# A change to a kernel

A Trainium2 kernel in raw Bass. Each change is traced through the code before it is run; then its result is given, and at the end why.

## The inputs

From the reference program:

~~~python
kernel_name = 'mk_cond_seq_d2_seqx_r8_4e81e3'
~~~

The reference program's inputs, by name, type and shape:

~~~text
x: float32 [2, 512, 144]
cond_1152: float32 [2, 144]
L0_cond_w_adaln: float32 [144, 864]
L0_cond_b_adaln: float32 [864]
L0_cond_w_qkv: float32 [144, 432]
L0_cond_b_qkv: float32 [432]
L0_cond_w_proj: float32 [144, 144]
L0_cond_b_proj: float32 [144]
L0_cond_w_gate: float32 [144, 4]
L0_cond_w1: float32 [4, 144, 576]
L0_cond_b1: float32 [4, 576]
L0_cond_w2: float32 [4, 576, 144]
L0_cond_b2: float32 [4, 144]
L1_cond_w_qkv: float32 [144, 432]
L1_cond_b_qkv: float32 [432]
L1_cond_w_proj: float32 [144, 144]
L1_cond_b_proj: float32 [144]
L1_cond_w_fc1: float32 [144, 576]
L1_cond_b_fc1: float32 [576]
L1_cond_w_fc2: float32 [576, 144]
L1_cond_b_fc2: float32 [144]
L1_cond_w_ada: float32 [144, 864]
L1_cond_b_ada: float32 [864]
~~~

## The kernel

This version passes the check below. Parts that the changes do not touch are left out, as marked.

~~~python
from contextlib import ExitStack
import concourse.bass as bass
from concourse import mybir
F32 = mybir.dt.float32
BF16 = mybir.dt.bfloat16
I32 = mybir.dt.int32
ALU = mybir.AluOpType
ACT = mybir.ActivationFunctionType
AX = mybir.AxisListType
P = 128
B, N, C = 2, 512, 144
NT = N // P
NH, HD = 16, 9
CR = C - P
E, HID = 4, 4 * C
CH = E * HID // P
E2 = E // 2
CHH = CH // 2
CH1 = -(-HID // P)
QKV = 3 + NT // 2
L = 2
EPS = 1e-6
SCALE = HD ** -0.5
PARTS = 3
PAIRS = PARTS * PARTS * HD
MROW = PAIRS
MPARTS = 2
SROWS = MROW + MPARTS
G = 4
HG = NH // G
UNIT_LEAD = 6
OW = 32
STACK = {0: ((0, 2), (16, 1), (32, 0)), 1: ((49, 1), (65, 0)), 2: ((82, 0),)}
BIAS_ROWS = (48, 81, 98)
ROWS = 99
MASK1, MASK2 = 49, 82
WCOLS = {}
_at = 0
for _name, _n in (("qkv0", 3 * C), ("proj0", C), ("gate", E), ("w1", E * HID),
                  ("qkv1", 3 * C), ("proj1", C), ("fc1", HID)):
    WCOLS[_name] = (_at, _n)
    _at += _n
WN = _at
def schedule():
    s = [("ada", 0, 0), ("ln", 0, 0), ("ada", 0, 1), ("ada", 0, 2), ("turn", 0, 0, "a"), ("ada", 1, 0),
         ("ln", 0, 1), ("qkv", 0, 0, 0, QKV), ("ada", 1, 1), ("ada", 1, 2), ("turn", 0, 1, "a"), ("qkv", 0, 1, 0, QKV)]
    s += [("max", 0, u) for u in range(UNIT_LEAD)]
    for l in range(L):
        n0 = B * l
        after = {(4, 3): [("osplit", l, 0)], (5, 0): [("turn", l, 0, "a")], (5, 2): [("proj", l, 0), ("ln", l, 2)],
                 (7, 0): [("turn", l, 0, "b")]}
        if l == 0:
            after[7, 1] = [("gate", 0)]
        else:
            after[0, 3] = [("turn", l, 1, "a")]
            after[1, 0] = [("qkv", l, 1, 0, 1)]
            after[1, 1] = [("qkv", l, 1, 1, 2)]
            after[1, 2] = [("qkv", l, 1, 2, 3)]
            after[1, 3] = [("qkv", l, 1, 3, QKV)]
        for g in range(B * HG):
            for k in range(NT):
                s += [("slot", n0, g, k)] + after.get((g, k), [])
        s += [("tail", n0, 0), ("tail", n0, 1), ("tail", n0, 2), ("osplit", l, 1)]
        if l == 0:
            s += [("fc1", 0, 0, 0, CHH), ("turn", 0, 1, "a"), ("fc2", 0, 0, 0, 2), ("proj", 0, 1), ("ln", 0, 3),
                  ("fc2", 0, 0, 2, NT), ("fc1", 0, 1, 0, CHH), ("turn", 0, 1, "b"), ("fc2", 0, 1, 0, 2),
                  ("gate", 1), ("fc2", 0, 1, 2, NT)]
            s += [("ln", 1, 0), ("fc1", 1, 0, 0, CHH), ("turn", 1, 0, "a"), ("fc2", 1, 0, 0, 2),
                  ("qkv", 1, 0, 0, QKV), ("fc2", 1, 0, 2, NT), ("fc1", 1, 1, 0, 5), ("max", B, 0),
                  ("fc1", 1, 1, 5, 7), ("max", B, 1), ("fc1", 1, 1, 7, CHH)]
            for j in range(NT):
                s += [("max", B, 2 + j), ("fc2", 1, 1, j, j + 1)]
            s += [("ln", 1, 1)]
        else:
            s += [("mlp1", 0, 0, 0, 1), ("turn", 1, 1, "a"), ("proj", 1, 1), ("ln", 1, 3), ("mlp1", 0, 0, 1, CH1),
                  ("mlp2", 0), ("turn", 1, 1, "b"), ("mlp1", 1, 0, 0, CH1), ("mlp2", 1)]
    return s
SCHED = schedule()
LATE0, LATE1 = 10, 6
PIECES = (((0, G), (G, 2 * G), (2 * G, NH)), tuple((h, h + G) for h in range(0, NH, G)))
PIECES_AT = (((0, 1), (0, 3), (1, 1), (1, 3)), ((2, 0), (2, 1), (2, 3), (3, 1)))
def pieces_after(stage):
    if stage[0] == "qkv" and stage[2] == 0 and stage[4] == QKV:
        return [(B * stage[1], piece) for piece in range(len(PIECES[0]))]
    if stage[0] == "slot" and stage[2:] in PIECES_AT[stage[1] // B]:
        return [(stage[1] + 1, PIECES_AT[stage[1] // B].index(stage[2:]))]
    return []
def unit_of(stage):
    u = stage[2] if stage[0] == "max" else NT * stage[2] + stage[3] + UNIT_LEAD if stage[0] == "slot" else None
    return u if u is not None and u < B * NH else None
def tiles_of(stage):
    return stage[3:5] if stage[0] == "max" and len(stage) > 3 else (0, NT)
def turns_pair(stage):
    if stage[0] not in ("max", "slot") or tiles_of(stage)[1] < NT:
        return None
    u = stage[2] if stage[0] == "max" else NT * stage[2] + stage[3] + UNIT_LEAD
    return (NH * stage[1] + u) // 2 - 1 if u % 2 == 0 and 2 <= u <= B * NH else None
def m_landed(pair):
    return (pair % 4, 16 * (pair // 4 + 1)) if 2 * pair < NH else (pair % 4, 16 * ((pair - NH // 2) // 4 + 1))
def finishes(stage):
    if stage[0] == "slot" and stage[2]:
        return stage[2] - 1, stage[3]
    if stage[0] == "tail":
        return B * HG - 1, stage[2]
    return None, None
def banks_used(stage):
    kind, s, t = stage[0], 0, 0
    if kind == "ada":
        t = B if stage[1:] == (0, 0) else 1
    elif kind == "turn":
        t = 2
    elif kind == "qkv":
        t = stage[4] - stage[3]
    elif kind == "proj":
        s = NT // 2
    elif kind == "gate":
        s = 1
    elif kind in ("fc1", "mlp1"):
        t = stage[4] - stage[3]
    elif kind == "fc2":
        s = E2 * (stage[4] - stage[3])
    elif kind == "mlp2":
        s = NT
    if kind == "slot":
        t += G
    u = unit_of(stage)
    if u is not None:
        s += tiles_of(stage)[1] - tiles_of(stage)[0]
    if turns_pair(stage) is not None:
        t += 1
    if finishes(stage)[1] == 2:
        s += 1
    return s, t
S_AT, T_AT = [0], [0]
# ... lines 135 to 138 left out
WHERE = {}
for _i, _stage in enumerate(SCHED):
    WHERE[_stage] = _i
PAIR_STAGE = [i for i, stage in enumerate(SCHED) if turns_pair(stage) is not None]
def pair_turned(pair):
    return T_AT[PAIR_STAGE[pair] + 1]
def tile_used(i):
    _, l, b, buf = SCHED[i]
    if buf == "b":
        return max(j for j, s in enumerate(SCHED)
                   if j > i and (s[:2] == ("fc1" if l == 0 else "mlp1", b)))
    first = min(j for j, s in enumerate(SCHED) if j > i and s[0] in ("qkv", "proj"))
    return max(j for j, s in enumerate(SCHED) if s[:3] == SCHED[first][:3])
BACK_STAGE = [i for i, stage in enumerate(SCHED) if finishes(stage)[1] == 2]
def turned_back(gn):
    return S_AT[BACK_STAGE[gn] + 1]
def scores_ended(n):
    n0, b = n - n % B, n % B
    return T_AT[WHERE[("slot", n0, HG * (b + 1) - 1, NT - 1)]] + G
def hidden_parts(e):
    lo, parts = (e % E2) * HID, []
    while lo < (e % E2 + 1) * HID:
        hi = min((lo // P + 1) * P, (e % E2 + 1) * HID)
        parts.append((lo // P, lo % P, lo % P + hi - lo))
        lo = hi
    return parts
def added_before(i):
    same = [j for j in range(i) if SCHED[j][0] == "fc2" and SCHED[j][1] == SCHED[i][1] and
            SCHED[j][3] < SCHED[i][4] and SCHED[i][3] < SCHED[j][4]]
    return same[-1] + 1 if same else i
def turned_at(i):
    kind, b = SCHED[i][0], SCHED[i][2 if SCHED[i][0] in ("qkv", "proj") else 1]
    buf = "a" if kind in ("qkv", "proj") else "b"
    return T_AT[max(j for j in range(i) if SCHED[j][0] == "turn" and SCHED[j][2:] == (b, buf)) + 1]
def hidden_made(i, c):
    for j in range(i - 1, -1, -1):
        if SCHED[j][0] in ("fc1", "mlp1") and SCHED[j][3] <= c < SCHED[j][4]:
            return T_AT[j] + c - SCHED[j][3] + 1
def build(nc, t, out):
    ctx = ExitStack()
    with ctx:
        def sb(name, shape, dt=F32):
            return ctx.enter_context(nc.sbuf_tensor(name, shape, dt))
        def sem(name):
            return ctx.enter_context(nc.semaphore(name))
        banks = [ctx.enter_context(nc.psum_tensor(f"bank{i}", [P, 512], F32)) for i in range(8)]
        S_BANKS, T_BANKS, O_BANKS = banks[0:3], banks[3:6], banks[6:8]
        NS, NTB = len(S_BANKS), len(T_BANKS)
        qk_dram = nc.dram_tensor("qk_parts", (B * L, 2, PARTS, HD * NH, N), BF16, kind="Internal").ap()
        mod_dram = nc.dram_tensor("modulation", (L, 3, B, 2, C), F32, kind="Internal").ap()
# ... lines 189 to 193 left out
        before = sb("before", [P, E, E])
        wqkv = [sb(f"wqkv{l}", [P, 3 * C]) for l in range(L)]
# ... lines 196 to 203 left out
        wstk = sb("wstk", [ROWS, WN], BF16)
# ... lines 205 to 214 left out
        mod = [sb(f"mod{l}", [P, B, 6, C]) for l in range(L)]
        x = sb("x", [P, B, NT, C])
        hN = sb("hN", [P, NT, C])
        stN = sb("stN", [P, NT, 100], BF16)
        rest = sb("rest", [P, NT, CR])
        oN = [sb(f"oN{b}", [P, NT, C]) for b in range(B)]
        hT = {"a": [sb("hTa", [P, N])] * B, "b": [sb(f"hTb{b}", [P, N]) for b in range(B)]}
        hS = {"a": [sb("hSa", [ROWS, N], BF16)] * B, "b": [sb(f"hSb{b}", [ROWS, N], BF16) for b in range(B)]}
        Qs = [sb(f"Qs{b}", [P, NH, N], BF16) for b in range(B)]
        Ks = [sb(f"Ks{b}", [P, NH, N], BF16) for b in range(B)]
        Va = [sb(f"Va{b}", [P, NT, NH, OW]) for b in range(B)]
        prob = sb("prob", [P, 2 * G * N])
        probs = prob[:, :].rearrange("p (k g n) -> p k g n", k=2, g=G)
        oT = sb("oT", [P, 2, N])
        nmax = sb("nmax", [P, 2, 2 * NT])
        mpart = sb("mpart", [P, 2, MPARTS, 2 * NT], BF16)
        mT = sb("mT", [MPARTS * 2 * NT, 2, P], BF16)
        rec = sb("rec", [P, NT, G])
        big = sb("big", [P, CHH * N])
        hmid = big[:, :].rearrange("p (c n) -> p c n", n=N)
        wraw = big[0:ROWS, 0:WN]
# ... lines 236 to 259 left out
        ld_c = sem("ld_c")
        ld_ada = [sem(f"ld_ada{l}") for l in range(L)]
        ld_qkv = sem("ld_qkv")
        ld_raw = [sem("ld_raw0"), sem("ld_raw1")]
        ld_w = [sem(f"ld_w{l}") for l in range(L)]
        c_ready = sem("c_ready")
        ones_ready = sem("ones_ready")
        ones_in = sem("ones_in")
        v_ready = [sem(f"v_ready{b}") for b in range(B)]
        s_full, s_free = sem("s_full"), sem("s_free")
        t_full, t_free = sem("t_full"), sem("t_free")
        silu_exp = sem("silu_exp")
        silu_done = sem("silu_done")
# ... lines 273 to 284 left out
        m_in = [sem(f"m_in{i}") for i in range(4)]
# ... lines 286 to 296 left out
        def _(sp):
            def row(v):
                return v.rearrange("(a n) -> a n", a=1)
# ... lines 300 to 328 left out
            for i, stage in enumerate(SCHED):
# ... lines 330 to 341 left out
                for n, piece in pieces_after(stage):
                    b, parts = n % B, qk_dram[n]
                    sp.wait_ge(qk_out[n], 4 * 16)
                    if n >= B:
                        sp.wait_ge(t_full, scores_ended(n - B))
                    lo, hi = PIECES[b][piece]
                    cols, done = slice(lo * N, hi * N), qk_in[n][piece]
                    src = parts[1].rearrange("j (d h) n -> d j (h n)", h=NH)[:, :, cols]
                    for i_ in range(PARTS):
                        r = HD * PARTS * i_
                        sp.dma_start(Ks[b][r:r + HD * PARTS, lo:hi, :], src).then_inc(done, 16)
                    src = parts[0].rearrange("i (d h) n -> (i d) (h n)", h=NH)[:, cols]
                    for j in range(PARTS):
                        sp.dma_start(Qs[b][j:PAIRS:PARTS, lo:hi, :], src).then_inc(done, 16)
                if stage[0] == "ada" and stage[1:] != (0, 0):
                    _, l, part = stage
                    sp.wait_ge(t_free, T_AT[i + 1])
                    sp.dma_start(mod_dram[l, part], mod_row[l, part]).then_inc(mod_out, 16)
                if stage == ("max", 0, UNIT_LEAD - 1):
                    sp.wait_ge(mod_out, 16 * (3 * L - 1))
                if stage[0] == "slot" and late:
                    done, place, source = late.pop(0)
                    sp.dma_start(place, source).then_inc(done, 16)
                pair = turns_pair(stage)
                if pair is not None and 2 * pair < NH:
                    n, h = 2 * pair // NH, 2 * pair % NH
                    sp.wait_ge(t_free, T_AT[i + 1])
                    sp.dma_start(Qs[n % B][MROW:SROWS, h:h + 2, :], mT[:, pair % 2, :]).then_inc(m_in[pair % 4], 16)
        @block.gpsimd
        def _(pool):
            G_ = nc.gpsimd
# ... lines 373 to 394 left out
            def link(ins):
                step[0] += 1
                ins.then_inc(pool_step, 1)
                pool.wait_ge(pool_step, step[0])
            def split_weights(a, n):
                raw, stk = wraw[:, a:a + n], wstk[:, a:a + n]
                link(G_.tensor_copy(stk, raw))
                link(G_.tensor_scalar(stk, stk, mask1[0:ROWS, 0:1], 0.0, ALU.mult, ALU.add))
                link(G_.tensor_tensor(raw, raw, stk, ALU.add))
                link(G_.tensor_copy(stk, raw))
                link(G_.tensor_scalar(stk, stk, mask2[0:ROWS, 0:1], 0.0, ALU.mult, ALU.add))
                return G_.tensor_tensor(stk, raw, stk, ALU.add)
# ... lines 407 to 445 left out
        def _(dve):
            V = nc.vector
            step = [0]
            def signal(ins):
                step[0] += 1
                ins.then_inc(dve_step, 1)
                return step[0]
            def link(ins):
                dve.wait_ge(dve_step, signal(ins))
            def take(at):
                dve.wait_ge(s_full, at + 1)
                return S_BANKS[at % NS]
            turn_stages = [i for i, stage in enumerate(SCHED) if stage[0] == "turn"]
            prepared = [0]
            def natural_free():
                if prepared[0]:
                    dve.wait_ge(t_full, T_AT[turn_stages[prepared[0] - 1] + 1])
                prepared[0] += 1
# ... lines 464 to 481 left out
            def heads_innermost(l):
                a = WCOLS[f"qkv{l}"][0]
                for src, dst in ((wqkv[l][:, :], wqk[l][:, :]), (wstk[:, a:a + 3 * C], wqk_stk[l][:, :])):
                    for w in range(2):
                        ins = V.tensor_copy(dst[:, w * P:(w + 1) * P].rearrange("p (d h) -> p d h", h=NH),
                                      src[:, w * C:(w + 1) * C].rearrange("p (h d) -> p d h", d=HD)[:, 0:HD - 1, :])
                    ins = V.tensor_copy(dst[:, 2 * P:2 * C], src[:, HD - 1:2 * C:HD])
                ins.then_inc(w_ready, 1)
            def norm(bs, l, b, shift, scale, amid=True):
                for c in range(B)[bs]:
                    for k in range(NT):
                        ins = V.bn_stats(stats[:, c, k, :], x[:, c, k, :])
                done = signal(ins)
                yield
                dve.wait_ge(dve_step, done)
                for c in range(B)[bs]:
                    for k in range(NT):
                        ins = V.bn_aggr(mv[:, c, k, :], stats[:, c, k, :])
                done = signal(ins)
                yield
                dve.wait_ge(dve_step, done)
                natural_free()
                def centre(tiles):
                    for k in tiles:
                        ins = V.scalar_tensor_tensor(hN[:, k, :], x[:, b, k, :], mv[:, b, k, 0:1],
                                                     mod[l][:, b, scale, :], ALU.subtract, ALU.mult)
                    return ins
                done = signal(V.tensor_scalar(var[:, bs, :], mv[:, bs, :, 1], EPS, None, ALU.add))
                yield
                dve.wait_ge(dve_step, done)
                r, bits = rs[:, bs, :], rs[:, bs, :].bitcast(I32)
                done = signal(V.tensor_single_scalar(bits, var[:, bs, :].bitcast(I32), 1, ALU.arith_shift_right))
                yield
                dve.wait_ge(dve_step, done)
                done = signal(V.tensor_scalar(bits, bits, -1.0, float(0x5F3759DF), ALU.mult, ALU.add))
                yield
                dve.wait_ge(dve_step, done)
                for newton in range(3):
                    if amid:
                        centre([newton])
                    done = signal(V.tensor_tensor(nw[:, bs, 0, :], r, r, ALU.mult))
                    yield
                    dve.wait_ge(dve_step, done)
                    if amid and newton == 1:
                        centre([3])
                    done = signal(V.scalar_tensor_tensor(nw[:, bs, 1, :], nw[:, bs, 0, :], -0.5, var[:, bs, :],
                                                         ALU.mult, ALU.mult))
                    yield
                    dve.wait_ge(dve_step, done)
                    done = signal(V.scalar_tensor_tensor(r, nw[:, bs, 1, :], 1.5, r, ALU.add, ALU.mult))
                    yield
                    dve.wait_ge(dve_step, done)
                if not amid:
                    dve.wait_ge(t_free, T_AT[WHERE[("ada", 0, 0)] + 1])
                    done = signal(centre(range(NT)))
                    yield
                    dve.wait_ge(dve_step, done)
                yield from norm_end(l, b, shift)
            def norm_end(l, b, shift):
                for k in range(NT):
                    ins = V.scalar_tensor_tensor(hN[:, k, :], hN[:, k, :], rs[:, b, k:k + 1], mod[l][:, b, shift, :],
                                                 ALU.mult, ALU.add)
                done = signal(ins)
                yield
                dve.wait_ge(dve_step, done)
                yield from split_stack(hN[:, :, P:C])
            def norm_again(l, b, shift, scale):
                natural_free()
                for k in range(NT):
                    ins = V.scalar_tensor_tensor(hN[:, k, :], x[:, b, k, :], mv[:, b, k, 0:1], mod[l][:, b, scale, :],
                                                 ALU.subtract, ALU.mult)
                done = signal(ins)
                yield
                dve.wait_ge(dve_step, done)
                yield from norm_end(l, b, shift)
            beside = []
            def advance():
                while beside:
                    if next(beside[0], "ended") != "ended":
                        return
                    beside.pop(0)
            def finish():
                while beside:
                    advance()
            def split_max_first(pair, s_at):
                if pair >= 2:
                    dve.wait_ge(t_full, pair_turned(pair - 2))
                dve.wait_ge(s_free, s_at)
                V.tensor_copy(mpart[:, pair % 2, 0, :], nmax[:, pair % 2, :]).then_inc(m_first, 1)
            def split_max_second(pair):
                dve.wait_ge(m_first, pair + 1)
                V.tensor_tensor(mpart[:, pair % 2, 1, :], nmax[:, pair % 2, :], mpart[:, pair % 2, 0, :],
                                ALU.subtract).then_inc(m_split, 1)
            def gate_rows(l, b, gate, tiles):
                return mod[l][:, b, gate, :].unsqueeze(1).to_broadcast([P, tiles, C])
            def split_chunk(n, c, copied):
                rows = (P, P, 2 * NH)[c]
                f, q = qkf[n][0:rows, c, :], qkp[n]
                dve.wait_ge(t_free, copied)
                done = signal(V.tensor_tensor(f, f, q[0:rows, c, 0, :], ALU.subtract))
                yield
                dve.wait_ge(dve_step, done)
                done = signal(V.tensor_copy(q[0:rows, c, 1, :], f))
                yield
                dve.wait_ge(dve_step, done)
                V.tensor_tensor(q[0:rows, c, 2, :], f, q[0:rows, c, 1, :], ALU.subtract).then_inc(qk_split, 1)
            def add_experts(b):
                done = signal(V.tensor_tensor(y[:, :, :], y[:, :, :], gate_rows(0, b, 5, NT), ALU.mult))
                yield
                dve.wait_ge(dve_step, done)
                done = signal(V.tensor_tensor(x[:, b], x[:, b], y[:, :, :], ALU.add))
                yield
                dve.wait_ge(dve_step, done)
            def add_mlp(b, read):
                dve.wait_ge(s_free, read)
                done = signal(V.tensor_tensor(y[:, :, :], y[:, :, :], gate_rows(1, b, 5, NT), ALU.mult))
                yield
                dve.wait_ge(dve_step, done)
                V.tensor_tensor(x[:, b], x[:, b], y[:, :, :], ALU.add).then_inc(x_ready, 1)
            V.memset(onesb, 1.0).then_inc(ones_ready, 1)
            for r in BIAS_ROWS:
                V.memset(stN[:, :, r:r + 1], 1.0)
            V.memset(ones[:, :], 1.0)
            V.memset(siluBr[:, :, :], 1.0)
            link(V.memset(Va[0][:, :, :, :], 0.0))
            V.memset(Va[0][:, :, :, HD:HD + 1], 1.0).then_inc(v_ready[0], 1)
            for i, stage in enumerate(SCHED):
                kind, s_at = stage[0], S_AT[i]
                if kind == "ada":
                    if stage[1:] == (0, 0):
# ... lines 612 to 637 left out
                elif kind == "turn":
                    finish()
                    if prepared[0] == 1:
                        dve.wait_ge(ld_qkv, 16)
                        dve.wait_ge(w_split, 1)
                        heads_innermost(0)
                elif kind == "qkv":
                    _, l, b, first, last = stage
                    n = B * l + b
                    chunks = [c for c in range(3) if first <= c < last]
                    if n == B * L - 1:
                        for c in chunks:
                            beside.append(split_chunk(n, c, T_AT[i] + c - first + 1))
                        continue
                    finish()
                    chunks = [split_chunk(n, c, T_AT[i] + c + 1) for c in chunks]
                    for part in range(PARTS):
# ... lines 655 to 748 left out
                if u is not None:
                    pair, odd = (NH * stage[1] + u) // 2, u % 2
                    half = pair % 2
                    for k in range(*tiles_of(stage)):
                        bank = take(s_at + k - tiles_of(stage)[0])
                        V.tensor_reduce(nmax[:, half, odd * NT + k:odd * NT + k + 1], bank[:, :], AX.X, ALU.max,
                                        negate=True).then_inc(s_free, 1)
                        if k == 0 and not odd and u:
                            split_max_first(pair - 1, s_at)
                        elif k == 1 and not odd and u:
                            split_max_second(pair - 1)
                        else:
                            advance()
                            if stage[1] and u < B * NH // 2:
                                advance()
                if turns_pair(stage) is not None and u is None:
                    split_max_first(turns_pair(stage), s_at)
                    split_max_second(turns_pair(stage))
                g, k = finishes(stage)
                if k == 1 and kind == "tail":
                    gn = HG * stage[1] + g
                    dve.wait_ge(p_used, NT * (gn + 1))
                    dve.wait_ge(s_full, turned_back(gn - 2))
                    V.tensor_copy(oT[:, gn % 2, :], O_BANKS[gn % 2][:, :]).then_inc(o_copied, 1)
                if k == 2:
                    b, hg = g // HG, g % HG
# ... lines 775 to 778 left out
                    V.tensor_tensor(dst, o[:, :, :, 0:HD], rec[:, :, :].unsqueeze(3).to_broadcast([P, NT, G, HD]),
                                    ALU.mult).then_inc(s_free, 1)
                    dve.wait_ge(s_free, at + 1)
        @block.scalar
        def _(act):
            A = nc.scalar
            last_use = {}
            def take(at):
                act.wait_ge(t_full, at + 1)
                return T_BANKS[at % NTB]
# ... lines 789 to 796 left out
            for i, stage in enumerate(SCHED):
# ... lines 798 to 828 left out
                elif kind == "qkv":
# ... lines 830 to 837 left out
                    if n == B + 1 and first == 0:
                        act.wait_ge(s_full, S_AT[WHERE[("fc2", 1, 1, NT - 1, NT)] + 1])
                    for c in range(first, last):
                        bank = take(t_at + c - first)
                        if c < 3:
                            rows = (P, P, 2 * NH)[c]
                            A.activation(qkf[n][0:rows, c, :], bank[0:rows, :], ACT.Copy)
                            A.activation(qkp[n][0:rows, c, 0, :], bank[0:rows, :], ACT.Copy).then_inc(t_free, 1)
                            continue
                        if c == 3 and n < B:
                            act.wait_ge(v_ready[n], 1)
                        elif c == 3:
                            act.wait_ge(p_used, NT * HG * (n - 1))
                        k = c - 3
                        A.activation(Va[b][:, 2 * k:2 * k + 2, :, 0:HD],
                                     bank[:, 0:2 * C].rearrange("p (t h d) -> p t h d", t=2, d=HD),
                                     ACT.Copy).then_inc(t_free, 1)
                elif kind == "gate":
                    b = stage[1]
                    act.wait_ge(logit_ready, b + 1)
                    if b:
                        act.wait_ge(cw_ready, b)
                    A.activation(gex[:, :, :], lg[:, :, :], ACT.Exp).then_inc(gate_exp, 1)
                elif kind in ("fc1", "mlp1"):
                    lo, hi = stage[3:5]
                    prev = [j for j in range(i) if SCHED[j][0] in ("fc2", "mlp2")]
                    if prev and lo == 0:
                        act.wait_ge(s_full, S_AT[prev[-1] + 1])
                    if stage[:2] == ("mlp1", 0) and lo == 0:
                        act.wait_ge(qk_out[B * L - 1], 4 * 16)
                    if kind == "fc1" and stage[1:] == (0, 0, 0, CHH):
                        act.wait_ge(w_split, 4)
                    for c in range(lo, hi):
                        rows = P if kind == "fc1" else min(P, HID - c * P)
                        bank = take(t_at + c - lo)
                        A.activation(hmid[0:rows, c, :], bank[0:rows, :], ACT.Gelu_apprx_tanh).then_inc(t_free, 1)
                if kind == "slot":
                    _, n0, g, k = stage
                    done = NT * (HG * n0 + g) + k
                    if g == 0 and k == 0:
                        act.wait_ge(qk_out[n0], 4 * 16)
                    for j in range(G):
                        bank = take(t_at + j)
                        if done >= 2 and j == 0:
                            act.wait_ge(p_used, done - 1)
                        A.activation(probs[:, k % 2, j, :], bank[:, :], ACT.Exp, scale=SCALE).then_inc(t_free, 1)
                pair = turns_pair(stage)
                if pair is not None:
                    if pair >= 2:
                        at, count = m_landed(pair - 2)
                        act.wait_ge((m_in if 2 * (pair - 2) < NH else m_pool)[at], count)
                    bank = take(T_AT[i + 1] - 1)
                    A.activation(mT[:, pair % 2, :], bank[0:MPARTS * 2 * NT, 0:P // 2].bitcast(BF16), ACT.Copy)\
                        .then_inc(t_free, 1)
                g, k = finishes(stage)
                if k == 1 and kind == "slot":
                    gn = HG * stage[1] + g
                    act.wait_ge(p_used, NT * (gn + 1))
                    if gn >= 2:
                        act.wait_ge(s_full, turned_back(gn - 2))
                    A.activation(oT[:, gn % 2, :], O_BANKS[gn % 2][:, :], ACT.Copy).then_inc(o_copied, 1)
            for n, (b, tiles) in enumerate(((0, slice(0, NT)), (1, slice(0, NT // 2)), (1, slice(NT // 2, NT)))):
                act.wait_ge(x_ready, n + 1)
                act.dma_start(out[b].rearrange("(t p) c -> p t c", p=P)[:, tiles, :],
                              x[:, b, tiles, :]).then_inc(stored, 16)
            act.wait_ge(stored, 16 * 3)
        @block.tensor
        def _(pe):
            M = nc.tensor
            turns = [0]
            from_attention = set()
            def fill_s(at):
                if at >= NS:
                    pe.wait_ge(s_free, at - NS + 1)
                return S_BANKS[at % NS]
            def fill_t(at):
                if at >= NTB:
                    pe.wait_ge(t_free, at - NTB + 1)
                return T_BANKS[at % NTB]
            def stacked(name, lo, hi):
                a, _ = WCOLS[name]
                return wstk[:, a + lo:a + hi]
            def second(n0, g, k):
                gn = HG * n0 + g
                b, h0 = g // HG, G * (g % HG)
                if k == 0 and gn >= 2:
                    pe.wait_ge(o_copied, gn - 1)
                pe.wait_ge(t_free, T_AT[WHERE[("slot", n0, g, k)]] + G)
                for j in range(G):
                    ins = M.matmul(O_BANKS[gn % 2][OW * j:OW * (j + 1), :], Va[b][:, k, h0 + j, :],
                                   probs[:, k % 2, j, :], start=(k == 0), stop=(k == NT - 1), skip_group_check=True)
                ins.then_inc(p_used, 1)
            for i, stage in enumerate(SCHED):
# ... lines 931 to 961 left out
                elif kind == "qkv":
# ... lines 963 to 966 left out
                    pe.wait_ge(w_ready, 1 + l)
                    pe.wait_ge(*((ld_qkv, 16) if l == 0 else (ld_w[1], 16 * LATE1)))
                    for c, lo, cols in ((0, 0, P), (1, P, P), (2, 2 * P, 2 * NH)):
                        if first <= c < last:
                            bank = fill_t(t_at + c - first)
                            M.matmul(bank[0:cols, :], wqk[l][:, lo:lo + cols], h[:, :], start=True, stop=False)
                            pe.wait_ge(t_free, turned)
                            M.matmul(bank[0:cols, :], wqk_stk[l][:, lo:lo + cols], s[:, :],
                                     start=False, stop=True).then_inc(t_full, 1)
                    for k2 in range(max(first - 3, 0), last - 3):
                        bank = fill_t(t_at + 3 + k2 - first)
                        for k in range(2):
                            at = slice((2 * k2 + k) * P, (2 * k2 + k + 1) * P)
                            M.matmul(bank[:, k * C:(k + 1) * C], h[:, at], wqkv[l][:, 2 * C:3 * C],
                                     start=True, stop=False)
                            ins = M.matmul(bank[:, k * C:(k + 1) * C], s[:, at], stacked(f"qkv{l}", 2 * C, 3 * C),
                                           start=False, stop=True)
                        ins.then_inc(t_full, 1)
                elif kind == "proj":
                    _, l, b = stage
                    h, s = hT["a"][b], hS["a"][b]
                    turned = turned_at(i)
                    pe.wait_ge(t_free, turned - 1)
                    pe.wait_ge(w_split, 2 if l == 0 else 4)
                    pe.wait_ge(ld_w[l], 16 * (LATE1 if l else LATE0))
                    for k2 in range(NT // 2):
                        bank = fill_s(s_at + k2)
                        for k in range(2):
                            at = slice((2 * k2 + k) * P, (2 * k2 + k + 1) * P)
                            M.matmul(bank[:, k * C:(k + 1) * C], h[:, at], wproj[l][:, :], start=True, stop=False)
                            if k2 == 0 and k == 0:
                                pe.wait_ge(t_free, turned)
                            ins = M.matmul(bank[:, k * C:(k + 1) * C], s[:, at], stacked(f"proj{l}", 0, C),
                                           start=False, stop=True)
                        ins.then_inc(s_full, 1)
                elif kind == "gate":
                    b = stage[1]
# ... lines 1004 to 1043 left out
                elif kind == "mlp2":
                    for k in range(NT):
                        bank = fill_s(s_at + k)
                        for c in range(CH1):
                            rows = min(P, HID - c * P)
                            if k == 0:
                                pe.wait_ge(t_free, hidden_made(i, c))
                            ins = M.matmul(bank[:, 0:C], hmid[0:rows, c, k * P:(k + 1) * P], wfc2[0:rows, c, :],
                                           start=(c == 0), stop=(c == CH1 - 1))
                        ins.then_inc(s_full, 1)
                u = unit_of(stage)
                first, last = tiles_of(stage)
                for k4 in range(NT):
                    if u is not None and first <= k4 < last:
                        n, h_ = stage[1] + u // NH, u % NH
                        b = n % B
                        for piece, (lo, _) in enumerate(PIECES[b]):
                            if k4 == 0 and h_ == lo:
                                pe.wait_ge(qk_in[n][piece], 16 * 2 * PARTS)
                        bank = fill_s(s_at + k4 - first)
                        M.matmul(bank[:, :], Qs[b][0:MROW, h_, k4 * P:(k4 + 1) * P], Ks[b][0:MROW, h_, :],
                                 start=True, stop=True).then_inc(s_full, 1)
                    if kind == "slot":
                        _, n0, g, k = stage
                        b, h0 = g // HG, G * (g % HG)
                        if n0 == 0 and g == 0 and k == 0 and k4 == 0:
                            pe.wait_ge(ones_in, 16 * B)
                        if k == 0 and k4 % 2 == 0:
                            pair = (NH * n0 + G * g + k4) // 2
                            at, count = m_landed(pair)
                            pe.wait_ge((m_in if 2 * pair < NH else m_pool)[at], count)
                        bank = fill_t(t_at + k4)
                        M.matmul(bank[:, :], Ks[b][0:SROWS, h0 + k4, k * P:(k + 1) * P], Qs[b][0:SROWS, h0 + k4, :],
                                 start=True, stop=True).then_inc(t_full, 1)
                if kind == "slot" and (g or k):
                    second(n0, *((g, k - 1) if k else (g - 1, NT - 1)))
# ... lines 1080 to 1095 left out
def kernel(**inputs):
# ... lines 1097 to 1102 left out
    for name, value in inputs.items():
        a = _np.ascontiguousarray(value)
        arrays[f"in_{name}_dram"] = a
        args[name] = nc.dram_tensor(f"in_{name}_dram", a.shape, _mybir.dt.from_np(a.dtype),
                                    kind="ExternalInput").ap()
    out = nc.dram_tensor("out_0_dram", (B, N, C), F32, kind="ExternalOutput").ap()
# ... lines 1109 to 1112 left out
~~~

## The check

Each version is built for the chip and then run in the instruction-level simulator with its race detector on. The run must end, and the outputs must be finite and agree with the reference within bounds. A version can fail by a data race, a semaphore race, a deadlock, NaN or inf, wrong values, a read of memory that it has not written, or a refusal by the build. The simulator fills memory that was never written with NaN and refuses most reads of bytes that still belong to an earlier tile.

## Change 1, to the kernel above

~~~diff
--- before.py
+++ after.py
@@ -43,20 +43,25 @@
 WN = _at
 def schedule():
     s = [("ada", 0, 0), ("ln", 0, 0), ("ada", 0, 1), ("ada", 0, 2), ("turn", 0, 0, "a"), ("ada", 1, 0),
-         ("ln", 0, 1), ("qkv", 0, 0, 0, QKV), ("ada", 1, 1), ("ada", 1, 2), ("turn", 0, 1, "a"), ("qkv", 0, 1, 0, QKV)]
-    s += [("max", 0, u) for u in range(UNIT_LEAD)]
+         ("ln", 0, 1), ("qkv", 0, 0, 0, 3), ("early", 0), ("qkv", 0, 0, 3, QKV), ("emax", 0, 0), ("early", 1),
+         ("emax", 0, 1), ("turn", 0, 1, "a"), ("emax", 0, 2), ("ada", 1, 1), ("emax", 0, 3), ("mturn", 0), ("mturn", 1)]
+    s += [("emax", 1, 0), ("ada", 1, 2)] + [("emax", 1, k) for k in range(1, NT)]
     for l in range(L):
         n0 = B * l
         after = {(4, 3): [("osplit", l, 0)], (5, 0): [("turn", l, 0, "a")], (5, 2): [("proj", l, 0), ("ln", l, 2)],
                  (7, 0): [("turn", l, 0, "b")]}
         if l == 0:
             after[7, 1] = [("gate", 0)]
+            after[0, 0] = [("qkv", l, 1, 0, 1)]
+            after[0, 1] = [("qkv", l, 1, 1, 2)]
+            after[0, 2] = [("qkv", l, 1, 2, 3)]
+            after[0, 3] = [("qkv", l, 1, 3, QKV)]
         else:
-            after[0, 3] = [("turn", l, 1, "a")]
-            after[1, 0] = [("qkv", l, 1, 0, 1)]
-            after[1, 1] = [("qkv", l, 1, 1, 2)]
-            after[1, 2] = [("qkv", l, 1, 2, 3)]
-            after[1, 3] = [("qkv", l, 1, 3, QKV)]
+            after[0, 2] = [("turn", l, 1, "a")]
+            after[0, 3] = [("qkv", l, 1, 0, 1)]
+            after[1, 0] = [("qkv", l, 1, 1, 2)]
+            after[1, 1] = [("qkv", l, 1, 2, 3)]
+            after[1, 2] = [("qkv", l, 1, 3, QKV)]
         for g in range(B * HG):
             for k in range(NT):
                 s += [("slot", n0, g, k)] + after.get((g, k), [])
@@ -65,8 +70,8 @@
             s += [("fc1", 0, 0, 0, CHH), ("turn", 0, 1, "a"), ("fc2", 0, 0, 0, 2), ("proj", 0, 1), ("ln", 0, 3),
                   ("fc2", 0, 0, 2, NT), ("fc1", 0, 1, 0, CHH), ("turn", 0, 1, "b"), ("fc2", 0, 1, 0, 2),
                   ("gate", 1), ("fc2", 0, 1, 2, NT)]
-            s += [("ln", 1, 0), ("fc1", 1, 0, 0, CHH), ("turn", 1, 0, "a"), ("fc2", 1, 0, 0, 2),
-                  ("qkv", 1, 0, 0, QKV), ("fc2", 1, 0, 2, NT), ("fc1", 1, 1, 0, 5), ("max", B, 0),
+            s += [("ln", 1, 0), ("fc1", 1, 0, 0, CHH - 1), ("turn", 1, 0, "a"), ("fc1", 1, 0, CHH - 1, CHH),
+                  ("qkv", 1, 0, 0, QKV), ("fc2", 1, 0, 0, NT), ("fc1", 1, 1, 0, 5), ("max", B, 0),
                   ("fc1", 1, 1, 5, 7), ("max", B, 1), ("fc1", 1, 1, 7, CHH)]
             for j in range(NT):
                 s += [("max", B, 2 + j), ("fc2", 1, 1, j, j + 1)]
@@ -78,9 +83,10 @@
 SCHED = schedule()
 LATE0, LATE1 = 10, 6
 PIECES = (((0, G), (G, 2 * G), (2 * G, NH)), tuple((h, h + G) for h in range(0, NH, G)))
-PIECES_AT = (((0, 1), (0, 3), (1, 1), (1, 3)), ((2, 0), (2, 1), (2, 3), (3, 1)))
+PIECES_AT = (((1, 1), (1, 3), (2, 1), (2, 3)), ((1, 3), (2, 0), (2, 2), (3, 0)))
+EARLY = 6
 def pieces_after(stage):
-    if stage[0] == "qkv" and stage[2] == 0 and stage[4] == QKV:
+    if stage[0] == "qkv" and stage[2] == 0 and stage[3] == 0:
         return [(B * stage[1], piece) for piece in range(len(PIECES[0]))]
     if stage[0] == "slot" and stage[2:] in PIECES_AT[stage[1] // B]:
         return [(stage[1] + 1, PIECES_AT[stage[1] // B].index(stage[2:]))]
@@ -91,6 +97,8 @@
 def tiles_of(stage):
     return stage[3:5] if stage[0] == "max" and len(stage) > 3 else (0, NT)
 def turns_pair(stage):
+    if stage[0] == "mturn":
+        return stage[1]
     if stage[0] not in ("max", "slot") or tiles_of(stage)[1] < NT:
         return None
     u = stage[2] if stage[0] == "max" else NT * stage[2] + stage[3] + UNIT_LEAD
@@ -103,6 +111,8 @@
     if stage[0] == "tail":
         return B * HG - 1, stage[2]
     return None, None
+def early_heads(group):
+    return range(G * group, min(G * (group + 1), EARLY))
 def banks_used(stage):
     kind, s, t = stage[0], 0, 0
     if kind == "ada":
@@ -111,6 +121,10 @@
         t = 2
     elif kind == "qkv":
         t = stage[4] - stage[3]
+    elif kind == "early":
+        t = 2
+    elif kind == "emax":
+        s = len(early_heads(stage[1]))
     elif kind == "proj":
         s = NT // 2
     elif kind == "gate":
@@ -218,7 +232,8 @@
         stN = sb("stN", [P, NT, 100], BF16)
         rest = sb("rest", [P, NT, CR])
         oN = [sb(f"oN{b}", [P, NT, C]) for b in range(B)]
-        hT = {"a": [sb("hTa", [P, N])] * B, "b": [sb(f"hTb{b}", [P, N]) for b in range(B)]}
+        hTb = sb("hTb", [P, B, N])
+        hT = {"a": [sb("hTa", [P, N])] * B, "b": [hTb[:, b, :] for b in range(B)]}
         hS = {"a": [sb("hSa", [ROWS, N], BF16)] * B, "b": [sb(f"hSb{b}", [ROWS, N], BF16) for b in range(B)]}
         Qs = [sb(f"Qs{b}", [P, NH, N], BF16) for b in range(B)]
         Ks = [sb(f"Ks{b}", [P, NH, N], BF16) for b in range(B)]
@@ -226,6 +241,10 @@
         prob = sb("prob", [P, 2 * G * N])
         probs = prob[:, :].rearrange("p (k g n) -> p k g n", k=2, g=G)
         oT = sb("oT", [P, 2, N])
+        wearly = sb("wearly", [P, 2, 2, P])
+        wearly_stk = Qs[1][:, :, :].rearrange("p h n -> p (h n)")[0:ROWS, NH * N - 4 * P:NH * N]\
+            .rearrange("p (s w c) -> p s w c", s=2, w=2)
+        qk_early = (oT, hTb)
         nmax = sb("nmax", [P, 2, 2 * NT])
         mpart = sb("mpart", [P, 2, MPARTS, 2 * NT], BF16)
         mT = sb("mT", [MPARTS * 2 * NT, 2, P], BF16)
@@ -263,6 +282,7 @@
         ld_raw = [sem("ld_raw0"), sem("ld_raw1")]
         ld_w = [sem(f"ld_w{l}") for l in range(L)]
         c_ready = sem("c_ready")
+        early_ready = sem("early_ready")
         ones_ready = sem("ones_ready")
         ones_in = sem("ones_in")
         v_ready = [sem(f"v_ready{b}") for b in range(B)]
@@ -357,13 +377,13 @@
                     _, l, part = stage
                     sp.wait_ge(t_free, T_AT[i + 1])
                     sp.dma_start(mod_dram[l, part], mod_row[l, part]).then_inc(mod_out, 16)
-                if stage == ("max", 0, UNIT_LEAD - 1):
+                if stage == ("emax", 1, NT - 1):
                     sp.wait_ge(mod_out, 16 * (3 * L - 1))
                 if stage[0] == "slot" and late:
                     done, place, source = late.pop(0)
                     sp.dma_start(place, source).then_inc(done, 16)
                 pair = turns_pair(stage)
-                if pair is not None and 2 * pair < NH:
+                if pair is not None and 2 * pair < NH and stage[0] != "mturn":
                     n, h = 2 * pair // NH, 2 * pair % NH
                     sp.wait_ge(t_free, T_AT[i + 1])
                     sp.dma_start(Qs[n % B][MROW:SROWS, h:h + 2, :], mT[:, pair % 2, :]).then_inc(m_in[pair % 4], 16)
@@ -487,6 +507,14 @@
                                       src[:, w * C:(w + 1) * C].rearrange("p (h d) -> p d h", d=HD)[:, 0:HD - 1, :])
                     ins = V.tensor_copy(dst[:, 2 * P:2 * C], src[:, HD - 1:2 * C:HD])
                 ins.then_inc(w_ready, 1)
+            def heads_early():
+                a = WCOLS["qkv0"][0]
+                for src, dst in ((wqkv[0][:, :], wearly), (wstk[:, a:a + 3 * C], wearly_stk)):
+                    for w in range(2):
+                        ins = V.tensor_copy(dst[:, :, w, :].rearrange("p s (j r) -> p s j r", j=G)[:, :, :, 0:HD],
+                                            src[:, w * C:w * C + 2 * G * HD]
+                                            .rearrange("p (s j d) -> p s j d", j=G, d=HD))
+                ins.then_inc(early_ready, 1)
             def norm(bs, l, b, shift, scale, amid=True):
                 for c in range(B)[bs]:
                     for k in range(NT):
@@ -602,6 +630,8 @@
             for r in BIAS_ROWS:
                 V.memset(stN[:, :, r:r + 1], 1.0)
             V.memset(ones[:, :], 1.0)
+            V.memset(wearly[:, :, :, :], 0.0)
+            V.memset(wearly_stk[:, :, :, :], 0.0)
             V.memset(siluBr[:, :, :], 1.0)
             link(V.memset(Va[0][:, :, :, :], 0.0))
             V.memset(Va[0][:, :, :, HD:HD + 1], 1.0).then_inc(v_ready[0], 1)
@@ -641,11 +671,18 @@
                         dve.wait_ge(ld_qkv, 16)
                         dve.wait_ge(w_split, 1)
                         heads_innermost(0)
+                        heads_early()
+                elif kind == "emax":
+                    _, group, k = stage
+                    for h in early_heads(group):
+                        bank = take(s_at + h - G * group)
+                        V.tensor_reduce(nmax[:, h // 2 % 2, h % 2 * NT + k:h % 2 * NT + k + 1], bank[:, :], AX.X,
+                                        ALU.max, negate=True).then_inc(s_free, 1)
                 elif kind == "qkv":
                     _, l, b, first, last = stage
                     n = B * l + b
                     chunks = [c for c in range(3) if first <= c < last]
-                    if n == B * L - 1:
+                    if b:
                         for c in chunks:
                             beside.append(split_chunk(n, c, T_AT[i] + c - first + 1))
                         continue
@@ -759,7 +796,8 @@
                             split_max_second(pair - 1)
                         else:
                             advance()
-                            if stage[1] and u < B * NH // 2:
+                            if u < B * NH // 2:
+                                advance()
                                 advance()
                 if turns_pair(stage) is not None and u is None:
                     split_max_first(turns_pair(stage), s_at)
@@ -852,6 +890,10 @@
                         A.activation(Va[b][:, 2 * k:2 * k + 2, :, 0:HD],
                                      bank[:, 0:2 * C].rearrange("p (t h d) -> p t h d", t=2, d=HD),
                                      ACT.Copy).then_inc(t_free, 1)
+                elif kind == "early":
+                    for w in range(2):
+                        bank = take(t_at + w)
+                        A.activation(qk_early[stage[1]][:, w, :], bank[:, :], ACT.Copy).then_inc(t_free, 1)
                 elif kind == "gate":
                     b = stage[1]
                     act.wait_ge(logit_ready, b + 1)
@@ -889,6 +931,10 @@
                     bank = take(T_AT[i + 1] - 1)
                     A.activation(mT[:, pair % 2, :], bank[0:MPARTS * 2 * NT, 0:P // 2].bitcast(BF16), ACT.Copy)\
                         .then_inc(t_free, 1)
+                    if kind == "mturn":
+                        act.wait_ge(t_free, T_AT[i + 1])
+                        act.dma_start(Qs[0][MROW:SROWS, 2 * pair:2 * pair + 2, :], mT[:, pair % 2, :])\
+                            .then_inc(m_in[pair % 4], 16)
                 g, k = finishes(stage)
                 if k == 1 and kind == "slot":
                     gn = HG * stage[1] + g
@@ -982,6 +1028,23 @@
                             ins = M.matmul(bank[:, k * C:(k + 1) * C], s[:, at], stacked(f"qkv{l}", 2 * C, 3 * C),
                                            start=False, stop=True)
                         ins.then_inc(t_full, 1)
+                elif kind == "early":
+                    pe.wait_ge(early_ready, 1)
+                    pe.wait_ge(t_free, T_AT[WHERE[("turn", 0, 0, "a")] + 1])
+                    for w in range(2):
+                        bank = fill_t(t_at + w)
+                        M.matmul(bank[:, :], wearly[:, stage[1], w, :], hT["a"][0][:, :], start=True, stop=False)
+                        M.matmul(bank[:, :], wearly_stk[:, stage[1], w, :], hS["a"][0][:, :], start=False, stop=True)\
+                            .then_inc(t_full, 1)
+                elif kind == "emax":
+                    _, group, k = stage
+                    pe.wait_ge(t_free, T_AT[WHERE[("early", group)] + 1])
+                    qk = qk_early[group]
+                    for h in early_heads(group):
+                        j = h - G * group
+                        rows = slice(P // G * j, P // G * j + HD)
+                        M.matmul(fill_s(s_at + j)[:, :], qk[rows, 0, k * P:(k + 1) * P], qk[rows, 1, :],
+                                 start=True, stop=True).then_inc(s_full, 1)
                 elif kind == "proj":
                     _, l, b = stage
                     h, s = hT["a"][b], hS["a"][b]
~~~

### Trace

1. The hunks, in order.
   - `schedule()`: the prologue `qkv 0 0` is split at 3. The stages `early`, `emax` and `mturn` replace `("max", 0, u)` for u = 0..5. `qkv 0 1` moves into slots (0,0)..(0,3), and layer 1's second qkv moves one slot earlier.
   - `schedule()`, first expert pair of batch 1: `fc1 1 0` is split at CHH-1 and the `fc2 1 0` halves are joined.
   - `PIECES_AT`, `EARLY`, `pieces_after`: new issue points for the Qs/Ks loads.
   - `turns_pair`, `early_heads`, `banks_used`: S and T bank counts for the new stages.
   - Buffers: `hTb` merged to [P,B,N], `wearly` new, `wearly_stk` inside Qs[1], `qk_early` = (oT, hTb), semaphore `early_ready`.
   - SP: `mod_out` wait moved; m DMA skipped for `mturn`.
   - DVE: `heads_early`, two memsets, the `emax` reduces, `if b:` for deferred splits, one more `advance()`.
   - ACT: `early` copies and an `mturn` DMA. PE: `early` and `emax` matmuls.

2. Tuple shapes. Do `("fc1", 1, 0, CHH - 1, CHH)` and its partner index correctly? Fields 3 and 4 are lo and hi, so chunks 0..7 and then 8 are made. `hidden_made` finds each by range. ACT's wait for the previous fc2 stands at lo == 0. This closes.

3. Bank counts. `early` uses 2 T banks and PE fills `t_at + w` for w = 0,1. `emax` uses 4 S banks in group 0 (heads 0..3) and 2 in group 1 (heads 4,5). PE fills `s_at + j`, and DVE takes `s_at + h - G * group`, the same j. The fourth head reuses the first head's bank, and `fill_s` waits for that head's `s_free`. `mturn` counts 1 T bank through `turns_pair`, and ACT takes `T_AT[i + 1] - 1`. The counts agree.

4. Early weights: who writes them? `wearly` (2·2·128 fp32) and `wearly_stk` (99 rows, 512 bf16 columns, exactly head 15 of Qs[1]) are memset, then `heads_early` copies 9 of each 32 columns: s = 2, j = 4, d = 9, or 72 columns, heads 0..7. The copies follow `ld_qkv` and `w_split`, and the last increments `early_ready`, which PE awaits. The unused columns hold zero, so ACT's 128-row copies read defined bank bytes.

5. Is head 15 of Qs[1] overwritten too soon? Heads 12..15 of n = 1 are loaded after slot (0,2,3), behind `sp.wait_ge(qk_out[n], 4 * 16)`. That output descends from the qkv 0 1 splits, which wait `t_free` for banks PE filled after `early 1`. The printed chain orders it, leaving out only the unseen qk_out issuer.

6. Does turn (0,1,"a") overwrite hTa while `early 1` reads it? `tile_used` names only the qkv stages. ACT, however, passes `take(t_at + w)` for both banks of early 1 before that turn, and those `t_full` values follow the last early matmuls. This closes for writes made by ACT. The turn's own ACT code is left out.

7. Row operands. `rows` start at 0, 32, 64 and 96, nine rows for both operands, fp32. The Trainium skill's TensorE page gives these as the row tile positions. Different row tiles of one tiling mode must not write one PSUM bank and quadrant together. Heads 0, 1 and 2 use three different banks, and head 3 waits as in step 3. `oT` and `hTb` are reused much later, behind `p_used` and subsequent PE stages.

8. Maxima. emax group 0 fills pairs 0 (half 0) and 1 (half 1). Both mturns split them before group 1 refills half 0 with pair 2, and mturn 1's DVE wait for `m_first` at 2 covers pair 0's reads. In slot (0,0,0), u = 6, `split_max_first(2)` waits `t_full` of pair 0's turn, and PAIR_STAGE reads mturn 0, mturn 1, slot (0,0,0). `m_first` counts 1, 2, 3. ACT's DMA waits `t_free` at `T_AT[i + 1]`, so mT is written before it is read. m_in[0] gets 16 from pair 0, and pair 4 adds only in slot (0,1,0), after PE's wait for 16 in slot (0,0,0).

9. Removed block: which waits went with the six `max` stages? On PE the unit loop holds `if k4 == 0 and h_ == lo:` then `pe.wait_ge(qk_in[n][piece], 16 * 2 * PARTS)`. For batch 0, PIECES has lo = 0, 4, 8. Before the change, unit 0 (h = 0) waited for piece 0 and unit 4 (h = 4) for piece 1. Units 0..5 of n = 0 are now never visited: `unit_of` yields None for `emax` and `mturn`, and slot (0,0,0) begins at u = 6. The first match is h = 8, in slot (0,0,2), for piece 2.

10. Does the new code put those waits elsewhere? `emax` on PE waits `t_free` for the early copies and `s_free` in `fill_s`, and `early` waits `early_ready` and `t_free`. Neither names `qk_in`. In slot (0,0,0), k4 = 0, PE waits `fill_s`, then reads `Qs[0][0:81, 6, 0:128]` and `Ks[0][0:81, 6, :]`, which belong to piece 1. It then waits `ones_in` and `m_in[0] >= 16`, and reads `Ks[0][0:83, 0, 0:128]` and `Qs[0][0:83, 0, :]`, which belong to piece 0.

11. Does another wait imply the loads landed? Pieces 0..2 are written by `sp.dma_start(Ks[b]...)` and `sp.dma_start(Qs[b]...)`, incrementing only `qk_in[0][piece]`. `m_in[0]` comes from ACT's own DMA of mT, which waits only `t_free`. `ones_in` is another transfer. ACT's slot wait on `qk_out[0]` covers the stores to DRAM, not the loads back. SP does not wait for its own loads. The DMA page of the Trainium skill says only the full completion count shows the data landed, and two DMAs are not ordered by sharing a queue. Even the piece 2 wait comes two slots after the first reads. Nothing orders the loads before these matmuls.

12. Which face shows first? The loads are issued when qkv 0 0 is split, while 24 reduces of 512 columns run before slot (0,0,0), so the bytes probably have landed and values may be right. If they have not, the matmul reads unwritten memory. The missing order exists on every schedule.

13. Remaining places. For n = 1, qkv 0 1 has its four parts in slots (0,0)..(0,3). Its loads begin after (0,1,1), and unit 16 arrives at slot (0,2,2). PE waits `qk_in[1][0]` there, because h = 0 is visited. Layer 1 keeps `max B` from unit 0, so its waits survive. Whether qkf[1] shares bytes with another buffer is left out and decides nothing here.

14. Weighing: sums, banks and weight layouts close. The certain fault is the lost wait for `qk_in[0][0]` and `qk_in[0][1]`, DMA writes to Qs[0] and Ks[0] unordered with PE reads in slot (0,0,0). The forecast is a data race report, with an unwritten read as the less likely first face.

Verdict before the run: it fails with a data race (chance of passing: 6 in 100).

### Result

The version deadlocked.

~~~text
DeadlockException: Deadlock detected!
simulate(): machine quiescent with 19 timeline(s) still parked — deadlock:
  core 0 I-2127: parked on SemWait { wait: SyncWait { sync_type: semaphore, id: 118, ant_name: Some("t_full"), wait_mode: sem_ge_imm, wait_value: Some(11), wait_reg: None }, receive_overhead_ns: 8 }
  core 0 I-3122: parked on SemWait { wait: SyncWait { sync_type: semaphore, id: 119, ant_name: Some("t_free"), wait_mode: sem_ge_imm, wait_value: Some(124), wait_reg: None }, receive_overhead_ns: 12 }
  core 0 I-404: parked on SemWait { wait: SyncWait { sync_type: semaphore, id: 119, ant_name: Some("t_free"), wait_mode: sem_ge_imm, wait_value: Some(86), wait_reg: None }, receive_overhead_ns: 8 }
  core 0 I-613: parked on SemWait { wait: SyncWait { sync_type: semaphore, id: 116, ant_name: Some("s_full"), wait_mode: sem_ge_imm, wait_value: Some(1), wait_reg: None }, receive_overhead_ns: 7 }
[cut]
~~~

## Trying a fix

The message, which is cut, shows I-3122 parked on `t_free` >= 124 and I-2127 on `t_full` >= 11. By the schedule they are PE and ACT, both in `early 0`. `WHERE` keeps a stage's last position, and `("turn", 0, 0, "a")` recurs after slot (0,5,0). Counting T banks gives 117 before that slot, plus 5, plus 2: 124. The prologue turn ends at 6. PE therefore waits for copies that need its own later matmuls; ACT's `take(10)` and DVE's `s_full` >= 1 starve. The repair must name the first turn: `turned_at` of the preceding qkv gives 6. No other printed lookup through `WHERE` is ambiguous. Steps 9 to 11 found a second fault, the lost `qk_in[0]` waits; they return before unit `EARLY` reads.

~~~diff
--- before.py
+++ after.py
@@ -1031,5 +1031,5 @@
                 elif kind == "early":
                     pe.wait_ge(early_ready, 1)
-                    pe.wait_ge(t_free, T_AT[WHERE[("turn", 0, 0, "a")] + 1])
+                    pe.wait_ge(t_free, turned_at(WHERE[("qkv", 0, 0, 0, 3)]))
                     for w in range(2):
                         bank = fill_t(t_at + w)
@@ -1122,5 +1122,5 @@
                         b = n % B
                         for piece, (lo, _) in enumerate(PIECES[b]):
-                            if k4 == 0 and h_ == lo:
+                            if k4 == 0 and (h_ == lo or u == EARLY and lo < EARLY):
                                 pe.wait_ge(qk_in[n][piece], 16 * 2 * PARTS)
                         bank = fill_s(s_at + k4 - first)
~~~

PE now waits for 6 copies, all earlier in ACT's order, so `early 0` can start. Before unit 6 it also waits for pieces 0 and 1 at 96 each, covering both the unit's and the slot's first reads; in layer 1 those waits repeat ones already met. The remaining risk is in left-out lines: the issuer of `qk_out` with the split qkv, and shared bytes behind `qkf[1]`. A hidden fault there is possible, yet passing is likelier. Chance of passing: 72 in 100.

The patched version passed the check.

The pass confirms that the cycle is gone; a chip was not tried. The first hunk cures it and gives up nothing of the change; the second, untested alone, makes unit 6 wait for piece 0, which could instead stand beside `ones_in`. The forecast's "6 copies, all earlier in ACT's order" rests on left-out lines, unsaid: the count is bank releases, four of `ada` stages and two of the turn, and the code that makes them is not printed.

## Why change 1 failed

`WHERE` is filled by `WHERE[_stage] = _i`, so a stage that the schedule repeats keeps only its last index. A count taken through it may lie after the very wait that uses it. Before the change no printed wait looked up a repeated stage; `turned_at` searches backwards from the user.

A chip would hang too: the wait cannot be satisfied, the first cause the Trainium skill's hang page lists.

The second rule: a wait inside a unit loop goes when its unit goes, so the first remaining reader of a load must take it over, unless another wait already orders that load before it.

The trace in hindsight. Step 10 said "`early` waits `early_ready` and `t_free`" and did not evaluate the new line's count. Step 6 had assumed that both early stages run. No step asked which index `WHERE[("turn", 0, 0, "a")]` holds, although the printed loop, the prologue entry and `(5, 0): [("turn", l, 0, "a")]` answer that.

Steps 9 to 11 are sound as code reading: units 0 to 5 took the waits for pieces 0 and 1 with them. In the patched version `u == EARLY and lo < EARLY` restores both at head 6. No run shows that race: the stall comes before the slot that would hold it, and a version with only the first hunk was not run. Step 12's remark that the bytes probably landed was unmeasured, and step 14 ranked as first a fault in a slot PE never reaches.

To carry over. When a new wait takes its count from a table keyed by schedule entries, check that the entry which the table keeps for a repeated key is the one meant, and compare the resulting number with the increments that can happen while the engine stands at that wait.
